# A change to a kernel

A Trainium2 kernel in Tile for eight cores. Each change is traced through the code before it is run; then its result is given, and at the end why.

## The inputs

From the reference program:

~~~python
kernel_name = 'mk_prb_d1_jaxref_r4_21e582'
~~~

The reference program's inputs, by name, type and shape, before any split over the cores:

~~~text
L0_attn_x: bfloat16 [4, 1024, 256]
L0_attn_Wq: bfloat16 [256, 256]
L0_attn_bq: bfloat16 [256]
L0_attn_Wk: bfloat16 [256, 256]
L0_attn_bk: bfloat16 [256]
L0_attn_Wv: bfloat16 [256, 256]
L0_attn_bv: bfloat16 [256]
L0_attn_Wo: bfloat16 [256, 256]
L0_attn_bo: bfloat16 [256]
L0_ffn_Wr: bfloat16 [256, 8]
L0_ffn_W1: bfloat16 [8, 256, 1024]
L0_ffn_b1: bfloat16 [8, 1024]
L0_ffn_W2: bfloat16 [8, 1024, 256]
L0_ffn_b2: bfloat16 [8, 256]
~~~

## The kernel

This version passes the check below.

~~~python
from collections import deque
import numpy as np
import ml_dtypes
from contextlib import ExitStack
from concourse import mybir
import concourse.bass as bass
F32 = mybir.dt.float32
BF = mybir.dt.bfloat16
I32 = mybir.dt.int32
U32 = mybir.dt.uint32
ACT = mybir.ActivationFunctionType
ALU = mybir.AluOpType
AX = mybir.AxisListType
ET = mybir.EngineType
GROUPS = [list(range(8))]
ALL8 = ("core_a", "core_b", "hbm")
N_A = 40
BOUND = (70.0 * 16.0) ** 2
def input_shard_spec():
    return {
        "L0_ffn_W1": (ALL8, None, None),
        "L0_ffn_b1": (ALL8, None),
        "L0_ffn_W2": (ALL8, None, None),
        "L0_ffn_b2": (ALL8, None),
    }
def _constants():
    b = ml_dtypes.bfloat16
    p = np.arange(128)
    ident = np.eye(128)
    upper = (p[:, None] < p[None, :]).astype(np.float32)
    iota = np.broadcast_to(p[None, :], (128, 128))
    perm = np.zeros((2, 128, 128))
    for a in range(2):
        for j in range(4):
            for i in range(16):
                perm[a, (2 * j + a) * 16 + i, 32 * j + i] = 1.0
    m = np.arange(32)
    blk = (p[:, None] // 16 == m[None, :] // 4).astype(np.float32)
    col = np.broadcast_to(np.arange(32)[None, :], (128, 32))
    row = np.broadcast_to(p[:, None], (128, 32))
    cb = np.concatenate([ident, upper, iota, perm[0], perm[1], blk, col, row], axis=1)
    cf = np.zeros((128, 96), np.float32)
    par = (p % 32) // 16
    quad = p // 32
    for a in range(2):
        cf[:, a] = par == a
        cf[:, 2 + a] = (par != a) & (p % 16 < 2)
        for s in range(2):
            cf[:, 4 + 2 * a + s] = (par == a) & (quad % 2 == s)
        for s in range(4):
            cf[:, 8 + 4 * a + s] = (par == a) & (quad == s)
    for k in range(5):
        cf[:, 16 + 7 * k:23 + 7 * k] = np.arange(1, 8)[None, :] * 2.0 ** (12 - 3 * k)
    inv = 1.0 / 10000.0 ** (np.arange(0, 16, 2, dtype=np.float32) / np.float32(16))
    fr = np.arange(1024, dtype=np.float32)[:, None] * inv[None, :]
    fr = np.repeat(fr, 2, axis=1).T
    cos = np.cos(fr)
    sin = np.sin(fr)
    sin[0::2] *= -1.0
    rope = np.stack([cos, sin], axis=1)
    rope = np.concatenate([rope, rope[:, :, :512]], axis=2)
    rope = np.tile(rope, (8, 1, 1))
    return cb.astype(b), cf, rope.astype(b)
def kernel(tc, ins, outs):
    nc = tc.nc
    V, S, P, T, D = nc.vector, nc.scalar, nc.gpsimd, nc.tensor, nc.sync
    x_all = ins["L0_attn_x"][:, :, :].flatten_outer_dims()
    cb_np, cf_np, rope_np = _constants()
    cb_d = nc.inline_tensor(cb_np, name="k_cb")
    cf_d = nc.inline_tensor(cf_np, name="k_cf")
    rope_d = nc.inline_tensor(rope_np, name="k_rope")
    pid = D.partition_id()
    half = pid % 2
    NOSYNC = mybir.DependencyInfo(mybir.DependencyClass.NoSync, mybir.DependencyReason.DATA)
    with ExitStack() as es:
        sb = es.enter_context(tc.sbuf_pool(name="sb", bufs=1))
        wk = es.enter_context(tc.sbuf_pool(name="wk", bufs=3))
        nmp = es.enter_context(tc.sbuf_pool(name="nm", bufs=1))
        pp = es.enter_context(tc.sbuf_pool(name="pp", bufs=8))
        dr = es.enter_context(tc.tile_pool(name="dr", bufs=1, space=bass.MemoryType.DRAM))
        psS = es.enter_context(tc.psum_pool(name="psS", bufs=2))
        psA = es.enter_context(tc.psum_pool(name="psA", bufs=1))
        psM = es.enter_context(tc.psum_pool(name="psM", bufs=2))
        psC = es.enter_context(tc.psum_pool(name="psC", bufs=1))
        x8 = sb.tile([128, 8, 256], BF, name="x8")
        cb = sb.tile([128, 768], BF, name="cb")
        ident, upper, iota = cb[:, 0:128], cb[:, 128:256], cb[:, 256:384]
        perm = [cb[:, 384:512], cb[:, 512:640]]
        blk = cb[:, 640:672]
        wr = sb.tile([128, 2, 8], BF, name="wr")
        W = {nm: sb.tile([128, 2, 256], BF, name="w_" + nm) for nm in ("Wq", "Wk", "Wv")}
        WS = {nm: sb.tile([128, 2, 256], BF, name="ws_" + nm) for nm in ("Wq", "Wk")}
        brow = sb.tile([3, 256], BF, name="brow")
        brs = sb.tile([3, 256], BF, name="brs")
        rope = sb.tile([128, 2, 1024], BF, name="rope")
        cf = sb.tile([128, 96], F32, name="cf")
        bos = sb.tile([1, 2, 256], BF, name="bos")
        wo = sb.tile([128, 2, 256], BF, name="wo")
        w1 = sb.tile([128, 2, 1024], BF, name="w1")
        w2 = sb.tile([128, 8, 256], BF, name="w2")
        b1h = sb.tile([128, 8], BF, name="b1h")
        mhalf = sb.tile([128, 4], F32, name="mhalf")
        ones = sb.tile([128, 128], BF, name="ones")
        mv = sb.tile([128, 8, 2], F32, name="mv")
        rstd = sb.tile([128, 8], F32, name="rstd")
        nmr = sb.tile([128, 8], F32, name="nmr")
        xn = sb.tile([128, 8, 256], BF, name="xn")
        xnT = sb.tile([128, 2, 1024], BF, name="xnT")
        xT = sb.tile([128, 2, 512], BF, name="xT")
        warm = sb.tile([128, 2], F32, name="warm")
        bc = sb.tile([128, 2, 6], F32, name="bc")
        bvs = sb.tile([128, 2], BF, name="bvs")
        a2a_i = sb.tile([128, 8, 12], F32, name="a2a_i")
        a2a_o = sb.tile([128, 8, 12], F32, name="a2a_o")
        pay = sb.tile([128, 32, 7], BF, name="pay")
        one64 = sb.tile([128, 64], F32, name="one64")
        vv = sb.tile([128, 8, 16, 32], BF, name="vv")
        dense = dr.tile([4096, 256], BF, name="dense")
        z = sb.tile([128, 2048], BF, name="z")
        mxc = sb.tile([128, 2], F32, name="mxc")
        def wload(eng, tile, nm):
            eng.dma_start(out=tile[:], in_=ins[nm][:, :].rearrange("(c p) n -> p c n", p=128))
        def swap_pairs(copy, dst, src):
            a = src.rearrange("p (n two) -> p n two", two=2)
            o = dst.rearrange("p (n two) -> p n two", two=2)
            for i in range(2):
                copy(o[:, :, i], a[:, :, 1 - i])
        def flat(t):
            return t[:].rearrange("p c n -> p (c n)")
        def bn(t):
            st = wk.tile([128, 6], F32, name="st")
            V.bn_stats(st[:], x8[:, t, :])
            return st
        def aggr(t, st):
            V.bn_aggr(mv[:, t, :], st[:])
        def inv_std(hh):
            ve = wk.tile([128, 4], F32, name="ve")
            sl = slice(4 * hh, 4 * hh + 4)
            V.tensor_scalar(ve[:], mv[:, sl, 1], 1e-5, None, op0=ALU.add)
            P.tensor_tensor(rstd[:, sl], ve[:], mhalf[:], op=ALU.pow)
        def stats(hh):
            ts = range(4 * hh, 4 * hh + 4)
            prev = None
            for t in ts:
                st = bn(t)
                if prev is not None:
                    aggr(t - 1, prev)
                prev = st
            aggr(4 * hh + 3, prev)
            inv_std(hh)
        def neg_mean(hh, eng):
            sl = slice(4 * hh, 4 * hh + 4)
            if eng is V:
                V.scalar_tensor_tensor(nmr[:, sl], in0=mv[:, sl, 0], scalar=-1.0, in1=rstd[:, sl], op0=ALU.mult, op1=ALU.mult)
            else:
                P.tensor_tensor(nmr[:, sl], mv[:, sl, 0], rstd[:, sl], op=ALU.mult)
                P.tensor_scalar(nmr[:, sl], nmr[:, sl], -1.0, None, op0=ALU.mult)
        def xnorm(t, eng):
            eng.tensor_scalar(xn[:, t, :], x8[:, t, :], rstd[:, t:t + 1], nmr[:, t:t + 1], op0=ALU.mult, op1=ALU.add)
        def transposes(pool, tag, src, t0, copies):
            pt = pool.tile([128, 2, 512], BF, name=tag)
            for t in range(4):
                for c in range(2):
                    T.transpose(pt[:, c, 128 * t:128 * t + 128], src[:, t0 + t, 128 * c:128 * c + 128], ident)
            for c, copy in enumerate(copies):
                copy(c, pt)
        order = es.enter_context(ExitStack())
        order.enter_context(tc.manual_schedule(engines={ET.DVE, ET.Pool, ET.Activation, ET.SP}))
        if True:
            S.dma_start(out=cb[:, 0:736], in_=cb_d[:, :])
            D.dma_start(out=x8[:, 0:4, :], in_=x_all[bass.ds(pid * 512, 512), :].rearrange("(t p) d -> p t d", p=128))
            S.dma_start(out=wr[:], in_=ins["L0_ffn_Wr"][:, :].rearrange("(c p) e -> p c e", p=128))
            wload(S, W["Wq"], "L0_attn_Wq")
            wload(S, W["Wk"], "L0_attn_Wk")
            for i, nm in enumerate(("bq", "bk", "bv")):
                D.dma_start(out=brow[i:i + 1, :], in_=ins["L0_attn_" + nm][:].rearrange("(o n) -> o n", o=1))
            V.memset(warm[:], 0.0)
            P.memset(mhalf[:], -0.5)
            P.memset(ones[:], 1.0)
            P.memset(mxc[:], 0.0)
            P.memset(one64[:], 1.0)
            P.memset(z[:], 0.0)
            P.memset(vv[:, :, :, 16:32], 1.0)
            S.activation(warm[:, 0:1], warm[:, 1:2], ACT.Exp)
            D.dma_start(out=rope[:], in_=rope_d[:, :, bass.ds(half * 512, 1024)])
            D.dma_start(out=cf[:], in_=cf_d[:, :])
            D.dma_start(out=x8[:, 4:8, :], in_=x_all[bass.ds((pid // 2) * 1024 + (1 - half) * 512, 512), :].rearrange("(t p) d -> p t d", p=128))
            wload(D, W["Wv"], "L0_attn_Wv")
            D.dma_start(out=b1h[:], in_=ins["L0_ffn_b1"][0, :].rearrange("(p c) -> p c", p=128))
            D.dma_start(out=bos[:, 0, :], in_=ins["L0_attn_bo"][:].rearrange("(o n) -> o n", o=1))
            D.dma_start(out=bos[:, 1, :], in_=ins["L0_ffn_b2"][:, :])
            wload(D, wo, "L0_attn_Wo")
            D.dma_start(out=w1[:], in_=ins["L0_ffn_W1"][0, :, :].rearrange("(c p) n -> p c n", p=128))
            D.dma_start(out=w2[:], in_=ins["L0_ffn_W2"][0, :, :].rearrange("(p c) n -> p c n", p=128))
            swap_pairs(P.tensor_copy, brs[:], brow[:])
            transposes(psS, "s", x8, 0, [lambda c, pt: S.copy(xT[:], pt[:])])
            stats(0)
            swap_pairs(S.copy, flat(WS["Wq"]), flat(W["Wq"]))
            lg = psC.tile([128, 5, 8], F32, name="c")
            for t in range(4):
                for c in range(2):
                    T.matmul(lg[:, t, :], lhsT=xT[:, c, 128 * t:128 * t + 128], rhs=wr[:, c, :], start=(c == 0), stop=(c == 1))
            for c in range(2):
                T.matmul(lg[:, 4, :], lhsT=ones[:], rhs=wr[:, c, :], start=(c == 0), stop=(c == 1))
            bps = psM.tile([128, 2, 6], F32, name="m")
            for t in range(2):
                T.matmul(bps[:, t, 0:3], lhsT=brow[:, 128 * t:128 * t + 128], rhs=ident[0:3, 0:3], start=True, stop=True)
                T.matmul(bps[:, t, 3:6], lhsT=brs[:, 128 * t:128 * t + 128], rhs=ident[0:3, 0:3], start=True, stop=True)
            b48 = [128, 4, 8]
            b84 = [128, 8, 4]
            csum = wk.tile([128, 1, 8], F32, name="csum")
            lo = sb.tile([128, 4, 8], F32, name="lo")
            mx = wk.tile([128, 4], F32, name="mx")
            sm = wk.tile([128, 4], F32, name="sm")
            rc = wk.tile([128, 4], F32, name="rc")
            ex = sb.tile([128, 4, 8], F32, name="ex")
            V.tensor_copy(csum[:], lg[:, 4:5, :])
            V.tensor_tensor(lo[:], csum[:].to_broadcast(b48), mv[:, 0:4, 0:1].to_broadcast(b48), op=ALU.mult)
            V.tensor_tensor(lo[:], lg[:, 0:4, :], lo[:], op=ALU.subtract)
            neg_mean(0, V)
            V.tensor_tensor(lo[:], lo[:], rstd[:, 0:4].unsqueeze(2).to_broadcast(b48), op=ALU.mult)
            P.tensor_copy(a2a_i[:, :, 4:8], rstd[:, 0:4].unsqueeze(1).to_broadcast(b84))
            P.tensor_copy(a2a_i[:, :, 8:12], nmr[:, 0:4].unsqueeze(1).to_broadcast(b84))
            xnorm(0, V)
            V.tensor_reduce(mx[:], lo[:], axis=AX.X, op=ALU.max)
            xnorm(1, V)
            V.tensor_tensor(lo[:], lo[:], mx[:].unsqueeze(2).to_broadcast(b48), op=ALU.subtract)
            S.activation(ex[:], lo[:], ACT.Exp)
            xnorm(2, V)
            xnorm(3, V)
            V.tensor_reduce(sm[:], ex[:], axis=AX.X, op=ALU.add)
            S.copy(bc[:], bps[:])
            swap_pairs(S.copy, flat(WS["Wk"]), flat(W["Wk"]))
            V.reciprocal(rc[:], sm[:])
            V.tensor_tensor(a2a_i[:, :, 0:4].rearrange("p e t -> p t e"), ex[:], rc[:].unsqueeze(2).to_broadcast(b48), op=ALU.mult)
            transposes(psS, "s", xn, 0, [lambda c, pt: S.copy(xnT[:, 0, 0:512], pt[:, 0, :]), lambda c, pt: V.tensor_copy(xnT[:, 1, 0:512], pt[:, 1, :])])
            with tc.collective(replica_groups=GROUPS, shared_outs=[a2a_o[:]], sems=1) as cc:
                (r,) = cc.sems
                inc = cc.remote_dma_broadcast_einops(a2a_o[:], a2a_i[:], remote_sem=r, rearrange="R p S f -> S p R f")
                cc.wait_inc(r, inc, acquire=[a2a_o[:]])
            stats(1)
            neg_mean(1, P)
            for t in range(4, 8):
                xnorm(t, P)
            for i in range(4):
                D.dma_start(out=dense[:].rearrange("(p q) d -> p (q d)", p=128)[:, i * 2048:(i + 1) * 2048], in_=z[:])
        NS = [4, 2, 4, 2]
        kg = [sb.tile([128, 1024], BF, name="kg%d" % g) for g in range(4)]
        qs = [sb.tile([128, NS[g], 512], BF, name="qs%d" % g) for g in range(4)]
        qf = [sb.tile([128, 512], BF, name="qf%d" % t) for t in range(2)]
        kf = [sb.tile([128, 1024], BF, name="kf%d" % t) for t in range(2)]
        tt = {}
        def proj(nm, t, sl, pool, act=False):
            n = sl.stop - sl.start
            if pool is psS:
                pab = psS.tile([128, 2, 512], F32, name="s")
                pa, pb = pab[:, 0, 0:n], pab[:, 1, 0:n]
            elif n == 256:
                pab = psM.tile([128, 2, 256], F32, name="m")
                pa, pb = pab[:, 0, :], pab[:, 1, :]
            else:
                pa = psM.tile([128, 512], F32, name="m")[:]
                pb = psM.tile([128, 512], F32, name="m")[:]
            for wt, ps in ((W["W" + nm], pa), (WS["W" + nm], pb)):
                for c in range(2):
                    T.matmul(ps, lhsT=wt[:, c, 128 * t:128 * t + 128], rhs=xnT[:, c, sl], start=(c == 0), stop=(c == 1))
            t1 = wk.tile([128, 512], BF, name="t1")[:, 0:n]
            t2 = wk.tile([128, 512], BF, name="t2")[:, 0:n]
            i = "qkv".index(nm)
            tt[nm] = (t1, t2)
            for k, (ps, to) in enumerate(((pa, t1), (pb, t2))):
                bias = bc[:, t, 3 * k + i:3 * k + i + 1]
                if act:
                    S.activation(to, ps, ACT.Identity, bias=bias)
                    V.tensor_tensor(to, to, rope[:, k, sl], op=ALU.mult)
                else:
                    V.scalar_tensor_tensor(to, in0=ps, scalar=bias, in1=rope[:, k, sl], op0=ALU.add, op1=ALU.mult)
                yield
        def kproj(t, hh, pool, eng, act=False):
            sl = slice(512 * hh, 512 * hh + 512)
            yield from proj("k", t, sl, pool, act)
            t1, t2 = tt["k"]
            eng.tensor_tensor(kf[t][:, sl], t1, t2, op=ALU.add)
            for a in range(2):
                eng.tensor_scalar(kg[2 * t + a][:, sl], kf[t][:, sl], cf[:, a:a + 1], cf[:, 2 + a:3 + a], op0=ALU.mult, op1=ALU.add)
        def qproj(t, qb, pool, eng):
            sl = slice(256 * qb, 256 * qb + 256)
            yield from proj("q", t, sl, pool)
            t1, t2 = tt["q"]
            eng.tensor_tensor(qf[t][:, sl], t1, t2, op=ALU.add)
            for a in range(2):
                g = 2 * t + a
                for s in range(NS[g]):
                    c = (8 + 4 * a + s) if NS[g] == 4 else (4 + 2 * a + s)
                    eng.tensor_scalar(qs[g][:, s, sl], qf[t][:, sl], cf[:, c:c + 1], None, op0=ALU.mult)
        def vproj(k2):
            ps = psM.tile([128, 2, 256], F32, name="m")
            for i in range(2):
                for c in range(2):
                    T.matmul(ps[:, i, :], lhsT=xnT[:, c, 128 * (2 * k2 + i):128 * (2 * k2 + i) + 128], rhs=W["Wv"][:, c, :], start=(c == 0), stop=(c == 1))
            V.tensor_copy(vv[:, 2 * k2:2 * k2 + 2, :, 0:16], ps[:].rearrange("p k (h i) -> p k h i", h=16))
            yield
        queue = deque()
        def fill(n=1):
            while n > 0 and queue:
                if next(queue[0][1], queue) is queue:
                    queue.popleft()
                else:
                    n -= 1
        def ensure(*keys):
            while any(k == key for k, _ in queue for key in keys):
                fill()
        def run(g):
            for _ in g:
                pass
        oT = [[sb.tile([128, 2, 256], BF, name="oT%d%d" % (qb, t)) for t in range(2)] for qb in range(2)]
        shuf = [16 + i % 16 for i in range(32)]
        state = {"last": None, "acc": None, "n": 0}
        pend = deque()
        ALLU = [(0, 2 * t + a, kc) for t in range(2) for kc in range(8) for a in range(2)]
        ALLU += [(1, a, kc) for kc in range(8) for a in range(2)]
        ALLU += [(1, 2 + a, kc) for a in range(2) for kc in range(8)]
        def scores(qb, g, kc):
            ensure(("k", g // 2, kc // 4), ("q", g // 2, qb))
            s = psS.tile([128, 4, 256], F32, name="s")
            for b in range(2):
                lo_, hi_ = (0, 128) if NS[g] == 4 else (64 * b, 64 * b + 64)
                sl = slice(2 * b, 2 * b + 2) if NS[g] == 4 else slice(0, 2)
                T.matmul(s[:, 2 * b:2 * b + 2, :], lhsT=kg[g][lo_:hi_, 128 * kc:128 * kc + 128], rhs=qs[g][lo_:hi_, sl, 256 * qb:256 * qb + 256], start=True, stop=True)
            p = pp.tile([128, 4, 256], BF, name="p")
            state["last"] = S.activation(p[:], s[:], ACT.Exp, scale=0.0625)
            pend.append((qb, g, kc, p))
        def pv(redo=False):
            qb, g, kc, p = pend.popleft()
            ensure(("v", kc // 2))
            t, a = g // 2, g % 2
            if a == 0 and kc == 0 and not redo:
                state["acc"] = psA.tile([128, 2, 256], F32, name="acc")
            acc = state["acc"]
            for j in range(4):
                i = T.matmul(acc[32 * j:32 * j + 32, a, :], lhsT=vv[:, kc, 8 * t + 2 * j + a, :], rhs=p[:, j, :], start=(a == 0 and kc == 0), stop=(kc == 7), skip_group_check=True)
                if kc == 0 and a == 0:
                    state[j] = i
                if kc == 0 and a == 1:
                    tc.add_manual_dep(i.ins, state[j].ins.name, NOSYNC, reason="the bank's first write clears its flags")
            if kc == 7 and (qb, t) == (1, 1):
                run(normalise(qb, t, acc, a, a + 1))
            elif kc == 7 and a == 1:
                g = normalise(qb, t, acc, 0, 2)
                if redo or qb == 1:
                    run(g)
                else:
                    queue.appendleft((("n", qb, t), g))
        def normalise(qb, t, acc, a0, a1):
            n = 256 * (a1 - a0)
            accs = nmp.tile([128, 512], F32, name="accs")
            rs = nmp.tile([128, 512], F32, name="rs")
            r32 = nmp.tile([128, 512], F32, name="r32")
            src = acc[:, a0:a1, :].rearrange("p a n -> p (a n)")
            if n == 512:
                V.tensor_copy(accs[:, 0:n], src)
                src = accs[:, 0:n]
                yield
            V.stream_shuffle(rs[:, 0:n], src, mask=shuf)
            yield
            for c in range(0, n, 128):
                V.reciprocal(r32[:, c:c + 128], rs[:, c:c + 128])
                yield
            V.tensor_tensor(oT[qb][t][:, a0:a1, :].rearrange("p a n -> p (a n)"), src, r32[:, 0:n], op=ALU.mult)
            yield
        def att(n=1, redo=False):
            for _ in range(n):
                if state["n"] == len(ALLU):
                    return
                scores(*ALLU[state["n"]])
                state["n"] += 1
                if len(pend) >= 4:
                    pv(redo)
                    pv(redo)
        def flush(redo=False):
            while pend:
                pv(redo)
        run(kproj(0, 0, psS, V, act=True))
        run(qproj(0, 0, psS, V))
        att(1)
        transposes(psM, "m", xn, 4, [lambda c, pt: S.copy(xnT[:, :, 512:1024], pt[:])])
        att(1)
        todo = (("v", 0), ("k", 0, 1), ("v", 1), ("v", 2), ("q", 1, 0), ("k", 1, 0), ("v", 3), ("k", 1, 1), ("q", 0, 1), ("q", 1, 1))
        for key in todo:
            if key[0] == "v":
                queue.append((key, vproj(key[1])))
            else:
                queue.append((key, (kproj if key[0] == "k" else qproj)(key[1], key[2], psM, P)))
        sc = sb.tile([128, 8, 4], F32, name="sc")
        V.tensor_copy(sc[:], a2a_o[:, :, 0:4])
        scv = sc[:].rearrange("p r t -> p (r t)")
        hi_i = sb.tile([128, 32], I32, name="hi_i")
        lo_i = sb.tile([128, 32], I32, name="lo_i")
        V.tensor_single_scalar(hi_i[:], scv.bitcast(I32), 15, op=ALU.logical_shift_right)
        V.tensor_single_scalar(lo_i[:], scv.bitcast(I32), 32767, op=ALU.bitwise_and)
        key1 = sb.tile([128, 32], F32, name="key1")
        V.tensor_copy(key1[:], hi_i[:])
        key2 = sb.tile([128, 32], F32, name="key2")
        V.tensor_copy(key2[:], lo_i[:])
        b732 = [128, 7, 32]
        def search(key, name):
            thr = sb.tile([128, 1], F32, name=name)
            V.memset(thr[:], 0.0)
            for k in range(5):
                st = cf[:, 16 + 7 * k:23 + 7 * k]
                ge = wk.tile(b732, BF, name="ge")
                V.scalar_tensor_tensor(ge[:], in0=key[:].unsqueeze(1).to_broadcast(b732), scalar=thr[:], in1=st.unsqueeze(2).to_broadcast(b732), op0=ALU.subtract, op1=ALU.is_ge)
                cnt = wk.tile([128, 7], BF, name="cnt")
                with nc.allow_low_precision("counts up to 32 are exact in bf16"):
                    V.tensor_reduce(cnt[:], ge[:], axis=AX.X, op=ALU.add)
                tot = psC.tile([128, 7], F32, name="c")
                T.matmul(tot[:], lhsT=ones[:], rhs=cnt[:], start=True, stop=True)
                fill()
                att(2)
                junk = wk.tile([128, 7], F32, name="junk")
                n = wk.tile([128, 1], F32, name="n")
                V.tensor_scalar(junk[:], tot[:], 1023.5, None, op0=ALU.is_ge, op1=ALU.add, accum_out=n[:])
                V.scalar_tensor_tensor(thr[:], in0=n[:], scalar=float(2 ** (12 - 3 * k)), in1=thr[:], op0=ALU.mult, op1=ALU.add)
            return thr
        pay3 = pay[:].rearrange("p (r t) k -> p r t k", r=8)
        P.tensor_copy(pay[:, :, 0], cb[:, 704:736])
        P.tensor_copy(pay[:, :, 1], cb[:, 672:704])
        P.tensor_copy(pay3[:, :, :, 2], a2a_o[:, :, 0:4])
        for k in range(2):
            src = a2a_o[:, :, 4 + 4 * k:8 + 4 * k]
            P.tensor_copy(pay3[:, :, :, 3 + 2 * k], src)
            P.tensor_tensor(pay3[:, :, :, 4 + 2 * k], src, pay3[:, :, :, 3 + 2 * k], op=ALU.subtract)
        h_t = search(key1, "h_t")
        dlt = sb.tile([128, 32], F32, name="dlt")
        V.tensor_scalar(dlt[:], key1[:], h_t[:], 1.0, op0=ALU.subtract, op1=ALU.min)
        V.tensor_scalar(dlt[:], dlt[:], -1.0, 32768.0, op0=ALU.max, op1=ALU.mult)
        V.tensor_tensor(key2[:], key2[:], dlt[:], op=ALU.add)
        l_t = search(key2, "l_t")
        ind = sb.tile([128, 2, 32], BF, name="ind")
        V.tensor_scalar(ind[:, 0, :], key2[:], l_t[:], None, op0=ALU.is_gt)
        V.tensor_scalar(ind[:, 1, :], key2[:], l_t[:], None, op0=ALU.is_equal)
        indf = ind[:].rearrange("p a c -> p (a c)")
        pf = psC.tile([128, 2, 64], F32, name="c")
        T.matmul(pf[:, 0, :], lhsT=upper, rhs=indf, start=True, stop=True)
        T.matmul(pf[:, 1, :], lhsT=ones[:], rhs=indf, start=True, stop=True)
        cs = sb.tile([128, 64], F32, name="cs")
        fill()
        att(2)
        V.tensor_tensor_scan(cs[:], one64[:], pf[:, 1, :], initial=0.0, op0=ALU.mult, op1=ALU.add)
        V.tensor_tensor(cs[:], cs[:], pf[:, 1, :], op=ALU.subtract)
        V.tensor_tensor(cs[:], cs[:], pf[:, 0, :], op=ALU.add)
        V.scalar_tensor_tensor(cs[:], in0=cs[:], scalar=-4096.0, in1=indf, op0=ALU.add, op1=ALU.mult)
        posi = sb.tile([128, 32], I32, name="posi")
        V.scalar_tensor_tensor(posi[:], in0=cs[:, 0:32], scalar=4096.0, in1=cs[:, 32:64], op0=ALU.add, op1=ALU.add)
        pl_i = sb.tile([128, 2, 32], I32, name="pl_i")
        V.tensor_single_scalar(pl_i[:, 0, :], posi[:], 127, op=ALU.bitwise_and)
        V.tensor_single_scalar(pl_i[:, 1, :], posi[:], 7, op=ALU.logical_shift_right)
        fill()
        att(1)
        plf = sb.tile([128, 2, 32], BF, name="plf")
        V.tensor_copy(plf[:], pl_i[:])
        ohh = sb.tile([128, 32, 8], BF, name="ohh")
        V.tensor_tensor(ohh[:], plf[:, 1, :].unsqueeze(2).to_broadcast([128, 32, 8]), iota[:, 0:8].unsqueeze(1).to_broadcast([128, 32, 8]), op=ALU.is_equal)
        rhs = sb.tile([128, 32, 7, 8], BF, name="rhs")
        idp = psC.tile([128, 56], F32, name="c")
        for q in range(4):
            cs8 = slice(8 * q, 8 * q + 8)
            b88 = [128, 8, 7, 8]
            V.tensor_tensor(rhs[:, cs8], pay[:, cs8].unsqueeze(3).to_broadcast(b88), ohh[:, cs8].unsqueeze(2).to_broadcast(b88), op=ALU.mult)
            oh = wk.tile([128, 8, 128], BF, name="oh")
            b8 = [128, 8, 128]
            V.tensor_tensor(oh[:], plf[:, 0, cs8].unsqueeze(2).to_broadcast(b8), iota.unsqueeze(1).to_broadcast(b8), op=ALU.is_equal)
            fill()
            att(2)
            for i in range(8):
                c = 8 * q + i
                T.matmul(idp[:], lhsT=oh[:, i, :], rhs=rhs[:, c, :, :].rearrange("p k h -> p (k h)"), start=(c == 0), stop=(c == 31))
        ids = sb.tile([128, 7, 8], F32, name="ids")
        V.tensor_copy(ids[:], idp[:].rearrange("p (k h) -> p k h", k=7))
        tok = sb.tile([128, 8], U32, name="tok")
        V.scalar_tensor_tensor(tok[:], in0=ids[:, 1, :], scalar=128.0, in1=ids[:, 0, :], op0=ALU.mult, op1=ALU.add)
        gat = ids[:, 2, :]
        rn = sb.tile([128, 2, 8], F32, name="rn")
        V.tensor_tensor(rn[:], ids[:, 3:7:2, :], ids[:, 4:7:2, :], op=ALU.add)
        xs = [sb.tile([128, 256], BF, name="xs%d" % s) for s in range(8)]
        XT = sb.tile([128, 2, 1024], BF, name="XT")
        for s in range(8):
            P.indirect_dma_start(out=xs[s][:], out_offset=None, in_=x_all, in_offset=bass.IndirectOffsetOnAxis(ap=tok[:, s:s + 1], axis=0))
        fill(2)
        att(2)
        nk = psM.tile([128, 512], F32, name="m")
        nq = psM.tile([64, 512], F32, name="m")
        for t in range(2):
            for hh in range(2):
                sq = wk.tile([128, 512], BF, name="sq")
                P.tensor_tensor(sq[:], kf[t][:, 512 * hh:512 * hh + 512], kf[t][:, 512 * hh:512 * hh + 512], op=ALU.mult)
                o = 64 * t + 32 * hh
                T.matmul(nk[o:o + 32, :], lhsT=blk, rhs=sq[:], start=True, stop=True)
            sq = wk.tile([128, 512], BF, name="sq")
            P.tensor_tensor(sq[:], qf[t][:], qf[t][:], op=ALU.mult)
            T.matmul(nq[32 * t:32 * t + 32, :], lhsT=blk, rhs=sq[:], start=True, stop=True)
        V.tensor_reduce(mxc[:, 0:1], nk[:], axis=AX.X, op=ALU.max)
        V.tensor_reduce(mxc[0:64, 1:2], nq[:], axis=AX.X, op=ALU.max)
        mxb = sb.tile([128, 2], BF, name="mxb")
        V.tensor_scalar(mxb[:], mxc[:], 1e18, None, op0=ALU.min)
        mt = psM.tile([1, 2, 128], F32, name="m")
        for i in range(2):
            T.matmul(mt[:, i, :], lhsT=mxb[:, i:i + 1], rhs=ident, start=True, stop=True)
        m2 = sb.tile([1, 2], F32, name="m2")
        V.tensor_reduce(m2[:], mt[:], axis=AX.X, op=ALU.max)
        flag = sb.tile([1, 1], I32, name="flag")
        V.tensor_scalar(flag[:], m2[:, 0:1], m2[:, 1:2], BOUND, op0=ALU.mult, op1=ALU.is_gt)
        b1s = sb.tile([128, 8], F32, name="b1s")
        V.tensor_copy(b1s[:], b1h[:])
        hT = sb.tile([128, 8, 1024], BF, name="hT")
        rsb = sb.tile([128, 8, 4, 256], BF, name="rsb")
        def prep(s):
            xg = wk.tile([128, 256], BF, name="xg")
            V.tensor_scalar(xg[:], xs[s][:], rn[:, 0, s:s + 1], rn[:, 1, s:s + 1], op0=ALU.mult, op1=ALU.add)
            pt = psM.tile([128, 2, 128], BF, name="m")
            for c in range(2):
                T.transpose(pt[:, c, :], xg[:, 128 * c:128 * c + 128], ident)
            V.tensor_copy(XT[:, :, 128 * s:128 * s + 128], pt[:])
        P.tensor_copy(bvs[:], bc[:, :, 2])
        for s in range(8):
            prep(s)
            fill(2)
            if state["n"] < N_A:
                att(1)
        while queue:
            fill()
        att(N_A - state["n"])
        flush()
        while queue:
            fill()
        fl = nc.values_load(flag[0:1, 0:1], engines=[ET.PE, ET.Activation, ET.DVE], min_val=0, max_val=1)
        order.close()
        with tc.If(fl > 0):
            for g in range(4):
                a, ns = g % 2, NS[g]
                for qt in range(4):
                    mxr = wk.tile([128, 4], F32, name="mxr")
                    for j in range(4):
                        s = psS.tile([128, 1024], F32, name="s")
                        lo_, hi_ = (0, 128) if ns == 4 else (64 * (j // 2), 64 * (j // 2) + 64)
                        for h in range(2):
                            T.matmul(s[:, 512 * h:512 * h + 512], lhsT=qs[g][lo_:hi_, j % ns, 128 * qt:128 * qt + 128], rhs=kg[g][lo_:hi_, 512 * h:512 * h + 512], start=True, stop=True)
                        V.tensor_reduce(mxr[:, j:j + 1], s[:], axis=AX.X, op=ALU.max)
                    neg = wk.tile([128, 4, 2], BF, name="neg")
                    V.tensor_scalar(neg[:, :, 0], mxr[:], -1.0, None, op0=ALU.mult)
                    V.scalar_tensor_tensor(neg[:, :, 1], in0=mxr[:], scalar=-1.0, in1=neg[:, :, 0], op0=ALU.mult, op1=ALU.subtract)
                    for s_ in range(ns):
                        pad = wk.tile([128, 4, 32], BF, name="pad")
                        V.memset(pad[:], 0.0)
                        o = 16 * (1 - a)
                        V.tensor_copy(pad[:, s_::ns, o:o + 2], neg[:, s_::ns, :])
                        tr = psM.tile([128, 128], F32, name="m")
                        T.matmul(tr[:], lhsT=pad[:].rearrange("p j i -> p (j i)"), rhs=ident, start=True, stop=True)
                        sl = qs[g][:, s_, 128 * qt:128 * qt + 128]
                        V.tensor_tensor(sl, sl, tr[:], op=ALU.add)
            state["n"] = 0
            att(N_A, redo=True)
            flush(redo=True)
        resid = sb.tile([128, 4, 256], F32, name="resid")
        cvec = sb.tile([128, 256], F32, name="cvec")
        wog = sb.tile([128, 4, 256], BF, name="wog")
        def residual():
            cps = psM.tile([128, 256], F32, name="m")
            for c in range(2):
                T.matmul(cps[:], lhsT=bvs[:, c:c + 1].to_broadcast([128, 128]), rhs=wo[:, c, :], start=(c == 0), stop=False)
            T.matmul(cps[:], lhsT=ones[0:1, :], rhs=bos[:, 0, :], start=False, stop=True)
            V.tensor_copy(cvec[:], cps[:])
            for t in range(4):
                P.tensor_tensor(resid[:, t, :], cvec[:], x8[:, t, :], op=ALU.add)
            for t in range(2):
                ps = psM.tile([128, 2, 256], F32, name="m")
                for a in range(2):
                    T.matmul(ps[:, a, :], lhsT=perm[a], rhs=wo[:, t, :], start=True, stop=True)
                V.tensor_copy(wog[:, 2 * t:2 * t + 2, :], ps[:])
        def ffn_up():
            prev = state["last"]
            for c in range(8):
                u = psS.tile([128, 1024], F32, name="s")
                for h in range(2):
                    for k in range(2):
                        T.matmul(u[:, 512 * h:512 * h + 512], lhsT=w1[:, k, c:1024:8], rhs=XT[:, k, 512 * h:512 * h + 512], start=(k == 0), stop=(k == 1))
                i = S.activation(hT[:, c, :], u[:], ACT.Gelu, bias=b1s[:, c:c + 1])
                tc.add_manual_dep(i.ins, prev.ins.name, NOSYNC, reason="table order")
                prev = i
            return prev
        scat = []
        def down(s):
            y = psM.tile([128, 256], F32, name="m")
            for c in range(8):
                T.matmul(y[:], lhsT=hT[:, c, 128 * s:128 * s + 128], rhs=w2[:, c, :], start=(c == 0), stop=False)
            T.matmul(y[:], lhsT=ones[0:1, :], rhs=bos[:, 1, :], start=False, stop=True)
            ys = sb.tile([128, 256], BF, name="ys%d" % s)
            V.tensor_scalar(ys[:], y[:], gat[:, s:s + 1], None, op0=ALU.mult)
            i = P.indirect_dma_start(out=dense[:], out_offset=bass.IndirectOffsetOnAxis(ap=tok[:, s:s + 1], axis=0), in_=ys[:], in_offset=None)
            for q in scat:
                tc.declare_no_dep(i.ins, q.ins, reason="slots hold distinct tokens")
            scat.append(i)
        def combine():
            with tc.collective(replica_groups=GROUPS, shared_outs=[rsb[:]], shared_ins=[dense[:]], sems=1) as cc:
                (r,) = cc.sems
                inc = cc.remote_dma_broadcast_einops(rsb[:], dense[:], remote_sem=r, rearrange="R (S t p) n -> S p R t n", sizes=dict(t=4, p=128))
                cc.wait_inc(r, inc, acquire=[rsb[:]])
        fps = {}
        def out_pre(qb):
            ps = psM.tile([128, 2, 256], F32, name="m")
            fps[qb] = ps
            for i in range(2):
                for r in range(8):
                    T.matmul(ps[:, i, :], lhsT=ident, rhs=rsb[:, r, 2 * qb + i, :], start=(i == 0 and r == 0), stop=False, skip_group_check=True)
        of = outs[0][:, :, :].flatten_outer_dims().rearrange("(r t p) d -> p r t d", r=8, t=4, p=128)
        def out_post(qb):
            ps = fps[qb]
            for t in range(2):
                for a in range(2):
                    for i in range(2):
                        T.matmul(ps[:, i, :], lhsT=oT[qb][t][:, a, 128 * i:128 * i + 128], rhs=wog[:, 2 * t + a, :], start=False, stop=(t == 1 and a == 1), skip_group_check=True)
            fin = sb.tile([128, 2, 256], BF, name="fin%d" % qb)
            V.tensor_tensor(fin[:], ps[:], resid[:, 2 * qb:2 * qb + 2, :], op=ALU.add)
            every = sb.tile([128, 8, 512], BF, name="every%d" % qb)
            with tc.collective(replica_groups=GROUPS, shared_outs=[every[:]], sems=1) as cc:
                (r,) = cc.sems
                inc = cc.remote_dma_broadcast_einops(every[:], fin[:].rearrange("p t d -> p (t d)"), remote_sem=r, repeat="R p f -> S p R f")
                cc.wait_inc(r, inc, acquire=[every[:]])
            for r in range(8):
                (D if r % 2 else S).dma_start(out=of[:, r, 2 * qb:2 * qb + 2], in_=every[:, r, :].rearrange("p (t d) -> p t d", t=2))
        state["glast"] = ffn_up()
        def unit():
            first = state["n"] == N_A
            scores(*ALLU[state["n"]])
            state["n"] += 1
            if first:
                tc.add_manual_dep(state["last"].ins, state["glast"].ins.name, NOSYNC, reason="table order")
            if len(pend) >= 4:
                pv()
                pv()
        for s in range(8):
            unit()
            down(s)
        combine()
        unit()
        unit()
        residual()
        while state["n"] < len(ALLU):
            unit()
        out_pre(0)
        out_post(0)
        out_pre(1)
        flush()
        out_post(1)
~~~

## The check

Each version is built for the chip and then run in the instruction-level simulator with its race detector on. The run must end, and the outputs must be finite and agree with the reference within bounds. A version can fail by a data race, a semaphore race, a deadlock, NaN or inf, wrong values, a read of memory that it has not written, or a refusal by the build. The simulator fills memory that was never written with NaN and refuses most reads of bytes that still belong to an earlier tile. Tile gives a tile its slot at its first write; tiles of one tag take their slots in the order in which the code first writes them, while other ready work may be reordered; a deadlock over slots is found when the kernel is built. The race detector takes semaphore waits and drains, with what follows from them, as order. Queue order serves between TensorE's matmuls and transposes, except in the row-tile case below; on another engine it does not order a compute instruction's write after an earlier compute instruction's read, whatever the distance. It also counts as data races, when nothing orders them, two engines on one PSUM bank and 32-partition quadrant, reads included; two matmuls from different row tiles of one tiling mode into one bank and quadrant; and two Pool instructions in which different Q7 cores both read or both write the same 16 partitions, the cores being counted from each operand's start partition. A wait on an engine's compute instruction covers its earlier compute instructions. Most reads of SBUF or PSUM bytes last written under another tensor's name are refused, padding included.

## Change 1, to the kernel above

~~~diff
--- before.py
+++ after.py
@@ -14,7 +14,8 @@
 ET = mybir.EngineType
 GROUPS = [list(range(8))]
 ALL8 = ("core_a", "core_b", "hbm")
-N_A = 40
+GELU_AT = 40
+N_A = 52
 BOUND = (70.0 * 16.0) ** 2
 def input_shard_spec():
     return {
@@ -244,9 +245,10 @@
                 xnorm(t, P)
             for i in range(4):
                 D.dma_start(out=dense[:].rearrange("(p q) d -> p (q d)", p=128)[:, i * 2048:(i + 1) * 2048], in_=z[:])
-        NS = [4, 2, 4, 2]
+        def ns(g, qb):
+            return 4 if g % 2 == 0 and qb == 0 else 2
         kg = [sb.tile([128, 1024], BF, name="kg%d" % g) for g in range(4)]
-        qs = [sb.tile([128, NS[g], 512], BF, name="qs%d" % g) for g in range(4)]
+        qs = [sb.tile([128, ns(g, 0), 512], BF, name="qs%d" % g) for g in range(4)]
         qf = [sb.tile([128, 512], BF, name="qf%d" % t) for t in range(2)]
         kf = [sb.tile([128, 1024], BF, name="kf%d" % t) for t in range(2)]
         tt = {}
@@ -290,9 +292,12 @@
             eng.tensor_tensor(qf[t][:, sl], t1, t2, op=ALU.add)
             for a in range(2):
                 g = 2 * t + a
-                for s in range(NS[g]):
-                    c = (8 + 4 * a + s) if NS[g] == 4 else (4 + 2 * a + s)
-                    eng.tensor_scalar(qs[g][:, s, sl], qf[t][:, sl], cf[:, c:c + 1], None, op0=ALU.mult)
+                for s in range(ns(g, qb)):
+                    c = (8 + 4 * a + s) if ns(g, qb) == 4 else (4 + 2 * a + s)
+                    if eng is V:
+                        V.tensor_scalar(qs[g][:, s, sl], qf[t][:, sl], cf[:, c:c + 1], None, op0=ALU.mult)
+                    else:
+                        eng.tensor_scalar(qs[g][:, s, sl], qf[t][:, sl], cf[:, c:c + 1], cf[:, 95:96], op0=ALU.mult, op1=ALU.add)
         def vproj(k2):
             ps = psM.tile([128, 2, 256], F32, name="m")
             for i in range(2):
@@ -324,8 +329,8 @@
             ensure(("k", g // 2, kc // 4), ("q", g // 2, qb))
             s = psS.tile([128, 4, 256], F32, name="s")
             for b in range(2):
-                lo_, hi_ = (0, 128) if NS[g] == 4 else (64 * b, 64 * b + 64)
-                sl = slice(2 * b, 2 * b + 2) if NS[g] == 4 else slice(0, 2)
+                lo_, hi_ = (0, 128) if ns(g, qb) == 4 else (64 * b, 64 * b + 64)
+                sl = slice(2 * b, 2 * b + 2) if ns(g, qb) == 4 else slice(0, 2)
                 T.matmul(s[:, 2 * b:2 * b + 2, :], lhsT=kg[g][lo_:hi_, 128 * kc:128 * kc + 128], rhs=qs[g][lo_:hi_, sl, 256 * qb:256 * qb + 256], start=True, stop=True)
             p = pp.tile([128, 4, 256], BF, name="p")
             state["last"] = S.activation(p[:], s[:], ACT.Exp, scale=0.0625)
@@ -347,10 +352,11 @@
                 run(normalise(qb, t, acc, a, a + 1))
             elif kc == 7 and a == 1:
                 g = normalise(qb, t, acc, 0, 2)
-                if redo or qb == 1:
+                if redo:
                     run(g)
                 else:
-                    queue.appendleft((("n", qb, t), g))
+                    next(g)
+                    queue.append((("n", qb, t), g))
         def normalise(qb, t, acc, a0, a1):
             n = 256 * (a1 - a0)
             accs = nmp.tile([128, 512], F32, name="accs")
@@ -385,7 +391,7 @@
         att(1)
         transposes(psM, "m", xn, 4, [lambda c, pt: S.copy(xnT[:, :, 512:1024], pt[:])])
         att(1)
-        todo = (("v", 0), ("k", 0, 1), ("v", 1), ("v", 2), ("q", 1, 0), ("k", 1, 0), ("v", 3), ("k", 1, 1), ("q", 0, 1), ("q", 1, 1))
+        todo = (("v", 0), ("k", 0, 1), ("v", 1), ("q", 1, 0), ("v", 2), ("k", 1, 0), ("v", 3), ("k", 1, 1), ("q", 0, 1), ("q", 1, 1))
         for key in todo:
             if key[0] == "v":
                 queue.append((key, vproj(key[1])))
@@ -416,11 +422,12 @@
                 tot = psC.tile([128, 7], F32, name="c")
                 T.matmul(tot[:], lhsT=ones[:], rhs=cnt[:], start=True, stop=True)
                 fill()
-                att(2)
+                att(1)
                 junk = wk.tile([128, 7], F32, name="junk")
                 n = wk.tile([128, 1], F32, name="n")
                 V.tensor_scalar(junk[:], tot[:], 1023.5, None, op0=ALU.is_ge, op1=ALU.add, accum_out=n[:])
                 V.scalar_tensor_tensor(thr[:], in0=n[:], scalar=float(2 ** (12 - 3 * k)), in1=thr[:], op0=ALU.mult, op1=ALU.add)
+                att(1)
             return thr
         pay3 = pay[:].rearrange("p (r t) k -> p r t k", r=8)
         P.tensor_copy(pay[:, :, 0], cb[:, 704:736])
@@ -486,30 +493,7 @@
         XT = sb.tile([128, 2, 1024], BF, name="XT")
         for s in range(8):
             P.indirect_dma_start(out=xs[s][:], out_offset=None, in_=x_all, in_offset=bass.IndirectOffsetOnAxis(ap=tok[:, s:s + 1], axis=0))
-        fill(2)
-        att(2)
-        nk = psM.tile([128, 512], F32, name="m")
-        nq = psM.tile([64, 512], F32, name="m")
-        for t in range(2):
-            for hh in range(2):
-                sq = wk.tile([128, 512], BF, name="sq")
-                P.tensor_tensor(sq[:], kf[t][:, 512 * hh:512 * hh + 512], kf[t][:, 512 * hh:512 * hh + 512], op=ALU.mult)
-                o = 64 * t + 32 * hh
-                T.matmul(nk[o:o + 32, :], lhsT=blk, rhs=sq[:], start=True, stop=True)
-            sq = wk.tile([128, 512], BF, name="sq")
-            P.tensor_tensor(sq[:], qf[t][:], qf[t][:], op=ALU.mult)
-            T.matmul(nq[32 * t:32 * t + 32, :], lhsT=blk, rhs=sq[:], start=True, stop=True)
-        V.tensor_reduce(mxc[:, 0:1], nk[:], axis=AX.X, op=ALU.max)
-        V.tensor_reduce(mxc[0:64, 1:2], nq[:], axis=AX.X, op=ALU.max)
-        mxb = sb.tile([128, 2], BF, name="mxb")
-        V.tensor_scalar(mxb[:], mxc[:], 1e18, None, op0=ALU.min)
-        mt = psM.tile([1, 2, 128], F32, name="m")
-        for i in range(2):
-            T.matmul(mt[:, i, :], lhsT=mxb[:, i:i + 1], rhs=ident, start=True, stop=True)
-        m2 = sb.tile([1, 2], F32, name="m2")
-        V.tensor_reduce(m2[:], mt[:], axis=AX.X, op=ALU.max)
-        flag = sb.tile([1, 1], I32, name="flag")
-        V.tensor_scalar(flag[:], m2[:, 0:1], m2[:, 1:2], BOUND, op0=ALU.mult, op1=ALU.is_gt)
+        P.tensor_copy(bvs[:], bc[:, :, 2])
         b1s = sb.tile([128, 8], F32, name="b1s")
         V.tensor_copy(b1s[:], b1h[:])
         hT = sb.tile([128, 8, 1024], BF, name="hT")
@@ -521,46 +505,6 @@
             for c in range(2):
                 T.transpose(pt[:, c, :], xg[:, 128 * c:128 * c + 128], ident)
             V.tensor_copy(XT[:, :, 128 * s:128 * s + 128], pt[:])
-        P.tensor_copy(bvs[:], bc[:, :, 2])
-        for s in range(8):
-            prep(s)
-            fill(2)
-            if state["n"] < N_A:
-                att(1)
-        while queue:
-            fill()
-        att(N_A - state["n"])
-        flush()
-        while queue:
-            fill()
-        fl = nc.values_load(flag[0:1, 0:1], engines=[ET.PE, ET.Activation, ET.DVE], min_val=0, max_val=1)
-        order.close()
-        with tc.If(fl > 0):
-            for g in range(4):
-                a, ns = g % 2, NS[g]
-                for qt in range(4):
-                    mxr = wk.tile([128, 4], F32, name="mxr")
-                    for j in range(4):
-                        s = psS.tile([128, 1024], F32, name="s")
-                        lo_, hi_ = (0, 128) if ns == 4 else (64 * (j // 2), 64 * (j // 2) + 64)
-                        for h in range(2):
-                            T.matmul(s[:, 512 * h:512 * h + 512], lhsT=qs[g][lo_:hi_, j % ns, 128 * qt:128 * qt + 128], rhs=kg[g][lo_:hi_, 512 * h:512 * h + 512], start=True, stop=True)
-                        V.tensor_reduce(mxr[:, j:j + 1], s[:], axis=AX.X, op=ALU.max)
-                    neg = wk.tile([128, 4, 2], BF, name="neg")
-                    V.tensor_scalar(neg[:, :, 0], mxr[:], -1.0, None, op0=ALU.mult)
-                    V.scalar_tensor_tensor(neg[:, :, 1], in0=mxr[:], scalar=-1.0, in1=neg[:, :, 0], op0=ALU.mult, op1=ALU.subtract)
-                    for s_ in range(ns):
-                        pad = wk.tile([128, 4, 32], BF, name="pad")
-                        V.memset(pad[:], 0.0)
-                        o = 16 * (1 - a)
-                        V.tensor_copy(pad[:, s_::ns, o:o + 2], neg[:, s_::ns, :])
-                        tr = psM.tile([128, 128], F32, name="m")
-                        T.matmul(tr[:], lhsT=pad[:].rearrange("p j i -> p (j i)"), rhs=ident, start=True, stop=True)
-                        sl = qs[g][:, s_, 128 * qt:128 * qt + 128]
-                        V.tensor_tensor(sl, sl, tr[:], op=ALU.add)
-            state["n"] = 0
-            att(N_A, redo=True)
-            flush(redo=True)
         resid = sb.tile([128, 4, 256], F32, name="resid")
         cvec = sb.tile([128, 256], F32, name="cvec")
         wog = sb.tile([128, 4, 256], BF, name="wog")
@@ -628,27 +572,89 @@
                 cc.wait_inc(r, inc, acquire=[every[:]])
             for r in range(8):
                 (D if r % 2 else S).dma_start(out=of[:, r, 2 * qb:2 * qb + 2], in_=every[:, r, :].rearrange("p (t d) -> p t d", t=2))
+        att(2)
+        for s in range(8):
+            prep(s)
+            fill(1)
+            if state["n"] < GELU_AT - 2:
+                att(1)
+        nk = psM.tile([128, 512], F32, name="m")
+        nq = psM.tile([64, 512], F32, name="m")
+        for t in range(2):
+            for hh in range(2):
+                sq = wk.tile([128, 512], BF, name="sq")
+                P.tensor_tensor(sq[:], kf[t][:, 512 * hh:512 * hh + 512], kf[t][:, 512 * hh:512 * hh + 512], op=ALU.mult)
+                o = 64 * t + 32 * hh
+                T.matmul(nk[o:o + 32, :], lhsT=blk, rhs=sq[:], start=True, stop=True)
+            sq = wk.tile([128, 512], BF, name="sq")
+            P.tensor_tensor(sq[:], qf[t][:], qf[t][:], op=ALU.mult)
+            T.matmul(nq[32 * t:32 * t + 32, :], lhsT=blk, rhs=sq[:], start=True, stop=True)
+        while state["n"] < GELU_AT:
+            att(1)
+            fill(1)
         state["glast"] = ffn_up()
-        def unit():
-            first = state["n"] == N_A
-            scores(*ALLU[state["n"]])
-            state["n"] += 1
-            if first:
+        while queue:
+            fill()
+        V.tensor_reduce(mxc[:, 0:1], nk[:], axis=AX.X, op=ALU.max)
+        V.tensor_reduce(mxc[0:64, 1:2], nq[:], axis=AX.X, op=ALU.max)
+        mxb = sb.tile([128, 2], BF, name="mxb")
+        V.tensor_scalar(mxb[:], mxc[:], 1e18, None, op0=ALU.min)
+        mt = psM.tile([1, 2, 128], F32, name="m")
+        for i in range(2):
+            T.matmul(mt[:, i, :], lhsT=mxb[:, i:i + 1], rhs=ident, start=True, stop=True)
+        m2 = sb.tile([1, 2], F32, name="m2")
+        V.tensor_reduce(m2[:], mt[:], axis=AX.X, op=ALU.max)
+        flag = sb.tile([1, 1], I32, name="flag")
+        V.tensor_scalar(flag[:], m2[:, 0:1], m2[:, 1:2], BOUND, op0=ALU.mult, op1=ALU.is_gt)
+        for s in range(8):
+            att(1)
+            if s == 0:
                 tc.add_manual_dep(state["last"].ins, state["glast"].ins.name, NOSYNC, reason="table order")
-            if len(pend) >= 4:
-                pv()
-                pv()
-        for s in range(8):
-            unit()
             down(s)
+            fill()
+        residual()
         combine()
-        unit()
-        unit()
-        residual()
+        while state["n"] < N_A:
+            att(1)
+            fill()
+        flush()
+        while queue:
+            fill()
+        fl = nc.values_load(flag[0:1, 0:1], engines=[ET.PE, ET.Activation, ET.DVE], min_val=0, max_val=1)
+        order.close()
+        with tc.If(fl > 0):
+            for g in range(4):
+                a = g % 2
+                for qt in range(4):
+                    m = ns(g, qt // 2)
+                    mxr = wk.tile([128, 4], F32, name="mxr")
+                    for j in range(4):
+                        s = psS.tile([128, 1024], F32, name="s")
+                        lo_, hi_ = (0, 128) if m == 4 else (64 * (j // 2), 64 * (j // 2) + 64)
+                        for h in range(2):
+                            T.matmul(s[:, 512 * h:512 * h + 512], lhsT=qs[g][lo_:hi_, j % m, 128 * qt:128 * qt + 128], rhs=kg[g][lo_:hi_, 512 * h:512 * h + 512], start=True, stop=True)
+                        V.tensor_reduce(mxr[:, j:j + 1], s[:], axis=AX.X, op=ALU.max)
+                    neg = wk.tile([128, 4, 2], BF, name="neg")
+                    V.tensor_scalar(neg[:, :, 0], mxr[:], -1.0, None, op0=ALU.mult)
+                    V.scalar_tensor_tensor(neg[:, :, 1], in0=mxr[:], scalar=-1.0, in1=neg[:, :, 0], op0=ALU.mult, op1=ALU.subtract)
+                    for s_ in range(m):
+                        pad = wk.tile([128, 4, 32], BF, name="pad")
+                        V.memset(pad[:], 0.0)
+                        o = 16 * (1 - a)
+                        V.tensor_copy(pad[:, s_::m, o:o + 2], neg[:, s_::m, :])
+                        tr = psM.tile([128, 128], F32, name="m")
+                        T.matmul(tr[:], lhsT=pad[:].rearrange("p j i -> p (j i)"), rhs=ident, start=True, stop=True)
+                        sl = qs[g][:, s_, 128 * qt:128 * qt + 128]
+                        V.tensor_tensor(sl, sl, tr[:], op=ALU.add)
+            state["n"] = 0
+            att(N_A, redo=True)
+            flush(redo=True)
         while state["n"] < len(ALLU):
-            unit()
+            att(1)
         out_pre(0)
         out_post(0)
         out_pre(1)
         flush()
+        while queue:
+            fill()
         out_post(1)
~~~

### Trace

1. The hunks in order.
 - Constants: `N_A` 40→52, new `GELU_AT`.
 - `ns(g, qb)` replaces `NS`; for qb 1, even groups use two slots of `qs[g]`.
 - `qproj` on Pool adds a second scalar, `cf[:, 95:96]`.
 - `pv`: outside redo it runs `next(g)` once and appends the generator to the queue's end; before it was `appendleft` or `run`.
 - `todo`: ("q",1,0) moves ahead of ("v",2).
 - `search`: `att(2)` is split in two.
 - The bound check (`nk`, `nq`, `mt`, tag "m" of psM), the `If`, `prep` and `ffn_up` move later; `fill(2)` before the gather's `att(2)` goes.
 - `unit()` is replaced by `att`.

2. `ns`. For g=0, qb=1, `c = 4+0+s` selects parity 0 and `quad % 2 == s`. `scores` reads partitions `64*b:64*b+64` and slots 0:2, so head j=2b+s meets quadrant j. The two K=64 matmuls come from different row tiles. `s` is 4 KiB per partition and each b writes 2 KiB of it, so each has its own bank. The redo uses `m = ns(g, qt // 2)` and touches only slots below m, all written by `qproj`. Closed.

3. `cf[:, 95:96]`. `cf` starts as zeros, and its last filled column is 16+28+6=50. Column 95 is loaded and zero, so the added operand changes no value. It is a [128,1] fp32 SBUF scalar, and Pool reads no PSUM there. Closed.

4. Redo at 52. Units 48..51 are (1,2,kc 0..3), so `acc` holds a partial sum at the `If`. The redo skips the tile call, its unit 48 clears the bits through `start`, and it ends at the same point. Unit 56 without `start` then overwrites clear bits in its own columns. Closed.

5. Queue yields. A v item yields once; k and q items twice. An item is popped when the next call exhausts it, at no cost, and the same `fill` goes on to the following item. The yields are: v0=1, k01=2-3, v1=4, q10=5-6, v2=7, k10=8-9, v3=10, k11=11-12, q01=13-14, q11=15-16. A 512-wide `normalise` left after `next(g)` has six more: shuffle, four reciprocals, the final multiply.

6. Pace of `pv`. Units 0 and 1 are issued before the queue is filled. From unit 3 up to the `flush()` before the `If`, each odd unit n finds `len(pend) >= 4` and runs `pv` for units n-3 and n-2.

7. First search, one `fill` and two units per trip.
 - Trip 1: yield 1; unit 3 runs pv 0,1, and `ensure(("v", 0))` takes yield 2.
 - Trip 2: yield 3; units 4,5.
 - Trip 3: yield 4; unit 7 runs pv 4,5 with kc=2, which needs v1: yield 5.
 - Trip 4: yield 6; unit 8 needs k01, already popped.
 - Trip 5: yield 7; unit 11 runs pv 8,9 with kc=4, which needs v2: yield 8.

8. Second search.
 - Trip 1: yield 9; units 12,13.
 - Trip 2: yield 10; unit 15 runs pv 12,13 with kc=6, which needs v3: yield 11.
 - Trip 3: yield 12; unit 17 runs pv 14,15. Unit 15 is (0,1,7), so `normalise(0,0)` is made, `next(g)` issues its copy into `accs`, and it goes behind q11.
 - Trips 4 and 5: yields 13 and 14; units 18..21.

9. Ranking part. `fill(); att(2)` gives yield 15 and units 22,23. `fill(); att(1)` gives yield 16 and unit 24. The four q trips each fill once and issue two units: yield 17 pops q11 and issues the shuffle, and 18, 19, 20 issue reciprocals 1, 2, 3. Units 25..32 are out, with units 30,31,32 in `pend`. Unit 32 needed q01, popped at yield 15. `normalise(0,0)` still owes reciprocal 4 and the multiply that reads `accs`.

10. Is anything filled before the next `pv`? After the gathers come `P.tensor_copy(bvs[:], ...)`, `b1s`, function definitions and the new `att(2)`. No `fill` stands there, since `fill(2)` was removed. Unit 33 makes `len(pend)` 4 and runs pv 30 and 31. Neither its scores nor these pvs meet a queued key in `ensure`: q01 and v3 are gone, and ("k", 0, 0) was never queued. Unit 31 is (0,3,7), so `normalise(0,1)` is created and `next(g)` runs at once.

11. That call makes a new `accs` from `nmp`, opened with `bufs=1`, and issues `V.tensor_copy(accs[:, 0:n], src)`. The only slot of tag `accs` belongs to the (0,0) tile. Its last reader is `V.tensor_tensor(oT[qb][t]..., src, r32..., op=ALU.mult)`, with `src = accs[:, 0:n]`, not yet issued in the code. It appears only with later fills in the `prep` loop.

12. Could the scheduler move that multiply ahead of the copy? `manual_schedule` names `ET.DVE`, and `order.close()` comes after all of this, so Vector keeps the code's order. The new copy needs the slot, the slot is freed only after the old multiply, and the multiply stands behind the copy on Vector. That is a cycle, independent of timing.

13. Did the earlier version meet it? It used `appendleft`, so the norm ran ahead of the other items. Unit 15's norm entered by the second search's third trip, and its remaining yields were drained well before unit 31. The new tail position is what leaves it unfinished.

14. Other places. `nk` and `nq` take both "m" slots until their reduces. By then all projections are popped (q11 at yield 17), and the remaining items are norms that use no psM, so nothing asks for a third "m" slot in between. `kf` and `qf` are complete for the same reason. `ffn_up` uses psS and needs `XT`, written by the eight `prep` calls before it. `table order` edges follow issue order.

15. Forecast: the `accs` slot cycle is certain on every schedule and shows when the kernel is built, ahead of any value or race question. A deadlock is expected.

Verdict before the run: it deadlocks (chance of passing: 4 in 100).

### Result

The version deadlocked.

~~~text
concourse.bass_interp.DeadlockException: Deadlock detected!
Tile acc_1028 (needed by I-1029, InstMatmult from kernel.py::346) is waiting for a slot of tag 'acc' (without tag= or offset=, a tile's tag is its name) of pool 'psA' (bufs=1); all of that tag's slots are held by acc_725.
Tile accs_1007 (needed by I-1010, InstTensorCopy from kernel.py::367) is waiting for a slot of tag 'accs' (without tag= or offset=, a tile's tag is its name) of pool 'nm' (bufs=1); all of that tag's slots are held by accs_690.
Tile sq_1115 (needed by I-1116, InstTensorTensor from kernel.py::586) is waiting for a slot of tag 'sq' (without tag= or offset=, a tile's tag is its name) of pool 'wk' (bufs=3); all of that tag's slots are held by sq_1106, sq_1109, sq_1112.
If the tiles on a line above must be live at the same time, raise bufs= for their tag or give some of them another tag.
Core 0, ins I-1017, InstTensorScalarPtr from kernel.py::503 deadlocked waiting for instruction I-1010, InstTensorCopy from kernel.py::367 to start in instruction I-1017
Core 0, ins I-1019, InstMatmult from kernel.py::506 deadlocked waiting for instruction I-1017, InstTensorScalarPtr from kernel.py::503 to complete in instruction I-1019
Core 0, ins I-1020, InstMatmult from kernel.py::506 deadlocked waiting for instruction I-1017, InstTensorScalarPtr from kernel.py::503 to complete in instruction I-1020
Core 0, ins I-1020, InstMatmult from kernel.py::506 deadlocked waiting for instruction I-1019, InstMatmult from kernel.py::506 to start in instruction I-1020
Core 0, ins I-1021, InstTensorCopy from kernel.py::507 deadlocked waiting for instruction I-1019, InstMatmult from kernel.py::506 to complete in instruction I-1021
Core 0, ins I-1021, InstTensorCopy from kernel.py::507 deadlocked waiting for instruction I-1020, InstMatmult from kernel.py::506 to complete in instruction I-1021
[cut]
~~~

## Trying a fix

Steps 9 to 12 found it: accs_1007, wanted by I-1010, waits for accs_690, and I-1017 stands behind I-1010. The acc and sq lines follow from that block. An older norm must be issued whole before another starts; draining it in `pv` needs no second slot and covers the `run` branch.

~~~diff
--- before.py
+++ after.py
@@ -349,4 +349,6 @@
                 if kc == 0 and a == 1:
                     tc.add_manual_dep(i.ins, state[j].ins.name, NOSYNC, reason="the bank's first write clears its flags")
+            if kc == 7:
+                ensure(*[key for key, _ in queue if key[0] == "n"])
             if kc == 7 and (qb, t) == (1, 1):
                 run(normalise(qb, t, acc, a, a + 1))
~~~

At the pv of unit 30 the fourth reciprocal and the multiply of the (0,0) norm are issued, so its `accs` is free before the copy of unit 31. The queue then holds no projection, and no slot is added. What remains is what the build never reached: the partial `acc` carried over the `If`, the dependency of unit 56 on a matmul inside it, and the collective now sent before it. These look sound. Chance of passing: 73 in 100.

The patched version passed the check.

The pass confirms that issuing the older norm whole removes the slot cycle; it does not show that the `If` arm ran, and the patched version was not run on a chip. The patch cures the fault and gives up the spread of the old norm's last two steps past unit 31. Guarding every `kc == 7` drains at unit 30, one unit before the need. Restoring `fill(2)` after the gathers would issue both steps too; no run tested that.

## Why change 1 failed

The deciding rule is the one-slot tag from `bufs=1` together with the code order of Vector under `manual_schedule`: the last read of the older tile has to be issued before the first write of the newer one. Before the change, `appendleft` put the norm at the queue's front, so the next fills finished it well before the next group ended.

On a chip. The build stops while the instructions are being ordered, so no program exists and nothing reaches a chip.

The trace in hindsight. The forecast was right, and by the real cause: steps 9 to 12 decided it and hold, and the message settles the doubt that step 12 raises about the scheduler. One point of step 1 is false: the call of `ffn_up` is unchanged in the diff and still follows unit 39, and the `If` that stood before it now stands after it. The 'acc' and 'sq' lines of the message were not forecast. Step 14 named no second fault, and the patched version passed with those places in it.

To carry over. When a change moves a generator's later steps to the back of a work queue, count the fills before the next generator of its kind starts: with a one-slot tag and an engine held in code order, the older one's last read must be issued before the newer one's first write.
